# A change to a kernel

A Trainium2 kernel in raw Bass. Each change is traced through the code before it is run; then its result is given, and at the end why.

## The inputs

The reference program's inputs, by name, type and shape:

~~~text
L0_attn_a_x: float32 [16, 256, 128]
L0_attn_a_Wq: float32 [128, 128]
L0_attn_a_bq: float32 [128]
L0_attn_a_Wk: float32 [128, 128]
L0_attn_a_bk: float32 [128]
L0_attn_a_Wv: float32 [128, 128]
L0_attn_a_bv: float32 [128]
L0_attn_b_w_tor: float32 [128, 128]
L0_attn_b_b_tor: float32 [128]
L0_attn_b_in_proj_w: float32 [384, 128]
L0_attn_b_in_proj_b: float32 [384]
L0_attn_b_out_w: float32 [128, 128]
L0_attn_b_out_b: float32 [128]
L0_ffn_Wr: float32 [128, 8]
L0_ffn_Wg: float32 [8, 128, 512]
L0_ffn_Wu: float32 [8, 128, 512]
L0_ffn_Wd: float32 [8, 512, 128]
~~~

## The kernel

This version passes the check below. Parts that the changes do not touch are left out, as marked.

~~~python
from contextlib import ExitStack
import numpy as np
import concourse.bass as bass
from concourse import mybir
F32 = mybir.dt.float32
F32R = mybir.dt.float32r
BF16 = mybir.dt.bfloat16
I32 = mybir.dt.int32
U32 = mybir.dt.uint32
ALU = mybir.AluOpType
ACT = mybir.ActivationFunctionType
X = mybir.AxisListType.X
P = 128
ROWS, POSITIONS, D = 16, 256, 128
TOKENS = ROWS * POSITIONS
# ... lines 16 to 20 left out
TB = BATCH * P
# ... lines 22 to 33 left out
ROW = D + 6
def constants():
    c = np.zeros((P, C_END), np.float32)
    p = np.arange(P)
    c[:, C_IDENT:C_UPPER] = np.eye(P)
    c[:, C_UPPER:C_BIAS] = p[:, None] < p[None, :]
    key = np.arange(32)
    same = (p[:, None] // 16) % 2 == key[None, :] // 16
    turn = (key[None, :] % 16 - p[:, None] % 16) % 16
    near = (turn == 0).astype(np.float32) + (turn == 1) + (turn == 15)
    c[:, C_BIAS:C_EYE] = np.where(same, near, np.float32(-1e30))
    c[:, C_EYE:C_EXPERT] = p[:, None] % 32 == key[None, :]
    c[:, C_EXPERT:C_BASE] = np.arange(EXPERTS)
    c[:, C_BASE:C_STEP] = np.arange(EXPERTS) * REGION
    c[:, C_STEP:C_ROOT] = np.arange(STEPS)
    c[:, C_ROOT] = -0.5
    c[:, C_TOKEN:C_TAIL] = 2 * (np.arange(TILES) * P + p[:, None])
    c[:, C_TAIL:C_HEAD] = 2 * (TOKENS + np.arange(EXPERTS + SPARE) * P + p[:, None])
    c[:, C_HEAD:C_END] = (p[:, None] % 32) // HD == np.arange(4)
    return c
class Signal:
    def __init__(self, sem, per=1):
        self.sem, self.per = sem, per
    def start(self, eng):
        eng.sem_inc(self.sem, 2 * self.per)
    def wait(self, eng, n, part=None):
        eng.wait_ge(self.sem, n * self.per + (2 * self.per + (self.per if part is None else part)))
    def before(self, eng, n, back):
        eng.wait_ge(self.sem, n * self.per + (3 - back) * self.per)
def settle(k, eng):
    eng.sem_inc(k.idle, 1)
def emptied(eng, sem, n, s, per):
    if s >= 2:
        eng.wait_ge(sem, (n - s % 2) * (per // 2))
def loop(eng, step, first, unroll, passes, end):
    for t in range(first):
        step(t, t)
    if passes:
        with eng.Fori(0, passes) as i:
            for v in range(unroll):
                step(i * unroll + (first + v), first + v)
    for t in range(first + unroll * passes, end):
        step(t, t)
class Kernel:
    pass
def allocate(nc, ctx):
    k = Kernel()
    k.nc = nc
    def sb(name, shape, dt=F32):
        return ctx.enter_context(nc.sbuf_tensor(name, shape, dt))
    k.idle = ctx.enter_context(nc.semaphore("idle"))
    k.used = []
    k.clearing = set()
    def sem(name):
        num = next(n for n in nc.free_semaphores if n not in k.clearing)
        k.used.append(nc.alloc_semaphore(name, num=num))
        return k.used[-1]
    k.sem = sem
    k.wide = [ctx.enter_context(nc.psum_tensor(f"wide{i}", [P, 1024], F32)) for i in range(4)]
    k.bank = [k.wide[i // 2][:, i % 2 * 512:(i % 2 + 1) * 512] for i in range(8)]
    k.stream = sb("stream", [P, TILES, ROW])
    k.const = sb("const", [P, C_END])
    k.ident = k.const[:, C_IDENT:C_UPPER]
    k.upper = sb("upper", [P, P], BF16)
    k.ones = sb("ones", [P, P], BF16)
    k.tails = sb("tails", [P, EXPERTS, ROW])
    k.step_expert = sb("step_expert", [P, STEPS])
    k.table = sb("table", [1, STEPS + BEHIND, 2], I32)
    k.wqk = [sb("wqk_a", [P, 2, D]), sb("wqk_b", [P, 2, D])]
    k.kbias = [sb("kbias_a", [P, 4]), sb("kbias_b", [P, 4])]
    k.eye, k.torus = sb("eye", [P, 32], BF16), sb("torus", [P, 32], BF16)
    k.region = sb("region", [P, EXPERTS], BF16)
    k.wv = [sb("wv_a", [P, D]), sb("wv_b", [P, D])]
    k.wout = sb("wout", [P, D])
    k.wr = sb("wr", [P, EXPERTS])
    k.cols = sb("cols", [P, 4])
    k.rows = sb("rows", [P, D])
    k.offset = sb("offset", [P, D], BF16)
    k.warm = sb("warm", [1, 8])
    k.wgu = sb("wgu", [P, EXPERTS, 2, 2, HIDDEN], F32R)
    k.wd = sb("wd", [P, EXPERTS, CHUNKS, D])
    return k
def crossed(ap, n, tiles):
    return ap.rearrange("(s b m t) c -> m b s (t c)", s=ROWS, b=8, t=tiles)[bass.ds(n, 1)].rearrange("m b s x -> (m b) s x")
def make_table(k, dve, r, ps):
    nc = k.nc
    links = [0]
    def then(ins):
        ins.then_inc(r.table_sem, 1)
        links[0] += 1
        dve.wait_ge(r.table_sem, links[0])
    dve.wait_ge(r.totals, 1)
    then(nc.vector.tensor_copy(r.count_i[:, :], ps[:, 0:EXPERTS]))
    then(nc.vector.tensor_scalar(r.tiles_i[:, :], r.count_i[:, :], P - 1, None, ALU.add))
    then(nc.vector.tensor_scalar(r.tiles_i[:, :], r.tiles_i[:, :], 7, None, ALU.arith_shift_right))
    then(nc.vector.tensor_copy(r.tiles_f[:, :], r.tiles_i[:, :]))
    nc.vector.tensor_scalar(r.jump[:, :], r.tiles_f[:, :], -float(P), float(REGION), ALU.mult, ALU.add)
    then(nc.vector.tensor_tensor_scan(r.upto[:, :], r.tiles_f[:, :], k.tails[:, 0, 0:EXPERTS], 0.0, ALU.add, ALU.add))
    steps = k.const[:, C_STEP:C_ROOT]
    wide = [P, STEPS, EXPERTS]
    then(nc.vector.tensor_tensor(r.past[:, :, :], steps.unsqueeze(2).to_broadcast(wide),
                                 r.upto[:, :].unsqueeze(1).to_broadcast(wide), ALU.is_ge))
    then(nc.vector.tensor_reduce(k.step_expert[:, :], r.past[:, :, :], X, ALU.add))
    then(nc.vector.tensor_tensor(r.past[:, :, :], r.past[:, :, :], r.jump[:, :].unsqueeze(1).to_broadcast(wide), ALU.mult))
    then(nc.vector.tensor_reduce(r.row_f[:, :], r.past[:, :, :], X, ALU.add))
    then(nc.vector.scalar_tensor_tensor(r.row_f[:, :], steps, float(P), r.row_f[:, :], ALU.mult, ALU.add))
    nc.vector.tensor_copy(k.table[:, 0:STEPS, 0], r.row_f[0:1, :])
    nc.vector.memset(r.capped, 0.0)
    then(nc.vector.memset(k.table[:, STEPS:, 0], 0))
    then(nc.vector.tensor_scalar(r.capped[:, BEHIND:BEHIND + STEPS], k.step_expert[0:1, :], float(EXPERTS - 1), None, ALU.min))
    nc.vector.scalar_tensor_tensor(k.table[:, :, 1], r.capped[:, 0:STEPS + BEHIND], float(EXPERTS),
                                   r.capped[:, BEHIND:STEPS + 2 * BEHIND], ALU.mult, ALU.add)
def counted(k, tag, *names):
    return [k.sem(f"{tag}_{x}") for x in names]
def first_layer(k, d):
    nc = k.nc
    tag = "la"
    BLK = 64
    (stat, moments, rooted, part_rooted, normed, turned, copied, q_ready, q_out, k_ready, k_out, v_ready, v_out) = counted(
        k, tag, "stat", "moments", "rooted", "part_rooted", "normed", "turned", "copied", "q_ready", "q_out", "k_ready",
        "k_out", "v_ready", "v_out")
    scored, peaked, shifted, risen, flat, flat_copied, mixed, mixed_copied, flipped, inverted, divided, based, summed = counted(
        k, tag, "scored", "peaked", "shifted", "risen", "flat", "flat_copied", "mixed", "mixed_copied", "flipped",
        "inverted", "divided", "based", "summed")
    (stat2, moments2, rooted2, part_rooted2, normed2, turned2, copied2, logits, taken, topped, indexed, hot_there, picked,
     seen_there, ranked, spotted, placed) = counted(
        k, tag, "stat2", "moments2", "rooted2", "part_rooted2", "normed2", "turned2", "copied2", "logits", "taken", "topped",
        "indexed", "hot", "picked", "seen", "ranked", "spotted", "placed")
    (staged0, staged1, staged2, staged3, weights_high, weights_low, wd_loaded, sent, kept, tails, totals, table_sem, gap, risen2, cleared,
     o_cleared, weighed) = counted(
        k, tag, "staged0", "staged1", "staged2", "staged3", "weights_high", "weights_low", "wd_loaded", "sent", "kept", "tails", "totals", "table",
        "gap", "risen2", "cleared", "o_cleared", "weighed")
    staged = (staged0, staged1, staged2, staged3)
    (fold_loaded, const_there, emptied_rows, prepared, folded, bias_there, bias_spread, bias_folded, spares, evened, evened_sum,
     parted, warm_there, unfolded, gap_scaled, ones_there) = counted(
        k, tag, "fold_loaded", "const_there", "emptied_rows", "prepared", "folded", "bias_there", "bias_spread", "bias_folded",
        "spares", "evened", "evened_sum", "parted", "warm_there", "unfolded", "gap_scaled", "ones_there")
    x_loaded = counted(k, tag, *(f"x{c}" for c in range(QUADS)))
    TORUS, Q, K, V = 2, 3, 4, 5
    FOLD_LOADS = 7
    psS = k.wide[0:2]
    psP, psO, psX = k.bank[4:6], k.bank[6], k.bank[7]
    with ExitStack() as ctx:
        sb = lambda name, shape, dt=F32: ctx.enter_context(nc.sbuf_tensor(f"{tag}_{name}", shape, dt))
        two = lambda name, shape, dt=F32: [sb(f"{name}{u}", shape, dt) for u in range(2)]
        stats, mom, root_in, rstd, nmr = (two(x, s) for x, s in (
            ("stats", [P, BATCH, 6]), ("mom", [P, BATCH, 2]), ("root_in", [P, 2, BATCH]), ("rstd", [P, BATCH]), ("nmr", [P, BATCH])))
        stats2, mom2, root_in2 = (two(x, s) for x, s in (
            ("stats2", [P, BATCH, 6]), ("mom2", [P, BATCH, 2]), ("root_in2", [P, 2, BATCH])))
        norm = sb("norm", [P, BATCH, D])
        x2T = sb("x2T", [P, TB])
        xT, qT = two("xT", [P, TB]), sb("qT", [P, TB])
        kz = two("kz", [P, 4, TB])
        stand = two("stand", [P, BATCH, 2, 8, 2 * (HD + 1)])
        prob = two("prob", [P, 2, 2 * TB])
        probT = [[[sb(f"probT{u}{gp}{w}", [P, TB]) for w in range(2)] for gp in range(2)] for u in range(2)]
        most = two("most", [P, HEADS])
        side = sb("side", [P, TB])
        inv = sb("inv", [P, 2 * HEADS])
        mix = two("mix", [P, 2, D])
        logit = sb("logit", [P, BATCH, EXPERTS])
        top = two("top", [P, BATCH, 8])
        index = sb("index", [P, BATCH, 8], U32)
        hot = two("hot", [P, BATCH, TOPK, EXPERTS])
        both = two("both", [P, BATCH + 1, EXPERTS], BF16)
        spot = sb("spot", [P, BATCH, TOPK, EXPERTS])
        place = sb("place", [P, TILES, TOPK], U32)
# ... lines 201 to 215 left out
        psF, psB, psE, psQ0 = psP[1], k.bank[2][:, 0:4], k.bank[2][:, 4:4 + EXPERTS], k.bank[3]
        block = ctx.enter_context(nc.Block(no_gpsimd_drain=True))
        @block.sync
        def _(sp):
# ... lines 220 to 253 left out
            for e in range(0, EXPERTS, 2):
                end = sp.value_load(r.count_i[0:1, e:e + 1], min_val=0, max_val=TOKENS)
                sp.dma_start(d.routed[bass.ds(end + e * REGION, P), :], k.tails[:, e, :]).then_inc(tails, 16)
# ... lines 257 to 261 left out
        def _(pool):
# ... lines 263 to 267 left out
            def root1(c):
                u = c % 2
                pool.wait_ge(moments, c + 1)
                nc.gpsimd.tensor_scalar(root_in[u][:, 0, :], mom[u][:, :, 1], EPS, None, ALU.add)
# ... lines 272 to 279 left out
            def root2(c):
# ... lines 281 to 283 left out
                nc.gpsimd.tensor_scalar(root_in2[u][:, 0, :], mom2[u][:, :, 1], EPS, None, ALU.add)
# ... lines 285 to 290 left out
            def bias_values(c):
# ... lines 292 to 294 left out
                nc.gpsimd.tensor_tensor(tile, tile, k.rows[:, :].unsqueeze(1).to_broadcast([P, BATCH, D]), ALU.add)\
                    .then_inc(based, 1)
            def residual(p):
# ... lines 298 to 300 left out
                nc.gpsimd.tensor_tensor(tile, mix[p % 2][:, :, :], tile, ALU.add).then_inc(summed, 1)
# ... lines 302 to 306 left out
            def dispatch(t):
# ... lines 308 to 311 left out
                for j in range(TOPK):
                    pool.indirect_dma_start(d.routed[:, :], bass.IndirectOffsetOnAxis(ap=place[:, t, j:j + 1], axis=0),
# ... lines 314 to 342 left out
        def _(pe):
# ... lines 344 to 361 left out
            def turn_x(c):
# ... lines 363 to 365 left out
                elif c == 1:
                    pe.wait_ge(copied, 1)
                for t in range(BATCH):
                    last = nc.tensor.transpose(psP[0][:, t * P:(t + 1) * P], norm[:, t, :], k.ident)
                last.then_inc(turned, 1)
            def project_k(c):
                pe.wait_ge(copied, c + 1)
# ... lines 373 to 378 left out
                nc.tensor.matmul(psX[:, :], k.wqk[0][:, 1, :], xT[c % 2][:, :], start=True, stop=True).then_inc(k_ready, 1)
            def project_q(c):
                if c >= 1:
                    pe.wait_ge(k_out, c + 1)
                nc.tensor.matmul(psX[:, :] if c else psQ0, k.wqk[0][:, 0, :], xT[c % 2][:, :], start=True, stop=True)\
                    .then_inc(q_ready, 1)
            def project_v(c):
# ... lines 386 to 389 left out
                for tb in range(2 * BATCH):
                    for cls in range(2):
                        last = nc.tensor.matmul(
                            psX[BLK * cls:BLK * (cls + 1), tb * 64:(tb + 1) * 64], xT[c % 2][:, tb * BLK:(tb + 1) * BLK],
                            k.wv[0][:, cls * 64:(cls + 1) * 64], start=True, stop=True, tile_position=(0, BLK * cls))
                last.then_inc(v_ready, 1)
            def turn_x2(c):
# ... lines 397 to 400 left out
                for t in range(BATCH):
                    last = nc.tensor.transpose(psP[0][:, t * P:(t + 1) * P], k.stream[:, c * BATCH + t, 0:D], k.ident)
# ... lines 403 to 445 left out
            def turn(p, gp, w):
# ... lines 447 to 452 left out
                if gp == 0 and w == 0:
                    c = p // 2
                    if p % 2 == 0:
                        pe.wait_ge(copied, min(c + 2, QUADS))
                    elif c >= 2:
                        pe.wait_ge(copied2, c - 1)
                for i in range(4):
                    at = ((i // 2 * 2 + w) * 4 + i % 2 * 2) * BLK
                    last = nc.tensor.transpose(psP[w][:, i * P:(i + 1) * P], prob[p % 2][:, gp, at:at + P], k.ident)
# ... lines 462 to 536 left out
        def _(dve):
# ... lines 538 to 598 left out
            def route(c):
# ... lines 600 to 617 left out
                nc.vector.tensor_tensor(both[u][:, 0:BATCH, :], hot[u][:, :, 0, :], hot[u][:, :, 1, :], ALU.add).then_inc(picked, 1)
            def count(c):
# ... lines 620 to 623 left out
                with nc.allow_low_precision(reason="whole numbers up to 64"):
                    nc.vector.tensor_reduce(both[1 - u][:, BATCH, :], both[u][:, :, :].rearrange("p t e -> p e t"), X, ALU.add)\
# ... lines 626 to 638 left out
            def find_places(c):
                u = c % 2
                dve.wait_ge(weighed, 3 * c + 3)
                nc.vector.scalar_tensor_tensor(k.stream[:, c * BATCH:(c + 1) * BATCH, D + 3], rise[u][:, :], -1.0,
                                               k.stream[:, c * BATCH:(c + 1) * BATCH, D + 2], ALU.add, ALU.mult)
                dve.wait_ge(spotted, c + 1)
                with nc.allow_low_precision(reason="one term of each sum is not zero, a whole number"):
                    nc.vector.tensor_reduce(place[:, c * BATCH:(c + 1) * BATCH, :], spot[:, :, :, :], X, ALU.add)\
                        .then_inc(placed, 1)
            def weigh(c):
                u = c % 2
                dve.wait_ge(risen2, c + 1)
                nc.vector.tensor_scalar(total[u][:, :], rise[u][:, :], 1.0, None, ALU.add).then_inc(weighed, 1)
# ... lines 652 to 656 left out
            def take_row():
                dve.wait_ge(bias_folded, 1)
                nc.vector.tensor_tensor(row[:, :], row[:, :], psF[:, 3 * D:4 * D], ALU.add).then_inc(parted, 1)
# ... lines 660 to 694 left out
            nc.vector.tensor_tensor(bias[:, :], psB[:, 2:3], cols[:, V:V + 1], ALU.add).then_inc(bias_there, 1)
            nc.vector.tensor_tensor(k.cols[:, 3:4], psB[:, 1:2], cols[:, K:K + 1], ALU.add).then_inc(bias_there, 1)
            nc.vector.tensor_scalar(k.cols[:, 2:3], psB[:, 0:1], cols[:, Q:Q + 1], SCALE, ALU.add, ALU.mult)
# ... lines 698 to 749 left out
        def _(act):
# ... lines 751 to 766 left out
            def out_xT(c):
# ... lines 768 to 770 left out
                nc.scalar.activation(xT[c % 2][:, :], psP[0], ACT.Copy).then_inc(copied, 1)
# ... lines 772 to 784 left out
            def out_v(c):
# ... lines 786 to 790 left out
                for cls in range(2):
                    half = slice(BLK * cls, BLK * (cls + 1))
                    last = nc.scalar.activation(
                        stand[c % 2][half, :, :, :, cls * (HD + 1):cls * (HD + 1) + HD].rearrange("p t b i e -> p (t b) i e"),
                        psX[half, :].rearrange("p (t i e) -> p t i e", i=8, e=HD), ACT.Copy)
                last.then_inc(v_out, 1)
            def out_x2T(c):
# ... lines 798 to 800 left out
                nc.scalar.activation(x2T[:, :], psP[0], ACT.Copy).then_inc(copied2, 1)
# ... lines 802 to 804 left out
            def out_flat(p, gp, w):
# ... lines 806 to 808 left out
                nc.scalar.activation(probT[p % 2][gp][w][:, :], psP[w], ACT.Copy).then_inc(flat_copied, 1)
            def out_side(p):
# ... lines 811 to 813 left out
                nc.scalar.activation(side[:, :], psO, ACT.Copy).then_inc(mixed_copied, 1)
# ... lines 815 to 817 left out
            def weight_high(s):
                act.wait_ge(staged[s % 4], 16 * (s // 4 + 1))
                nc.scalar.activation(k.wgu[:, s // 2, s % 2, 0, :], stage[s % 4][:, :], ACT.Copy).then_inc(weights_high, 1)
# ... lines 821 to 864 left out
            for e in range(1, EXPERTS, 2):
                end = act.value_load(r.count_i[0:1, e:e + 1], min_val=0, max_val=TOKENS)
                act.dma_start(d.routed[bass.ds(end + e * REGION, P), :], k.tails[:, e, :]).then_inc(tails, 16)
def second_layer(k, d):
# ... lines 869 to 871 left out
    (stat, moments, rooted, part_rooted, normed, turned, copied, q_ready, q_out, k_ready, k_out, v_ready, v_out) = counted(
        k, tag, "stat", "moments", "rooted", "part_rooted", "normed", "turned", "copied", "q_ready", "q_out", "k_ready",
# ... lines 874 to 877 left out
    back, back_copied, mapped, summed, half_joined, joined, cleared, o_cleared = counted(
        k, tag, "back", "back_copied", "mapped", "summed", "half_joined", "joined", "cleared", "o_cleared")
# ... lines 880 to 887 left out
    psP, psO, psX = k.bank[4:6], k.bank[6], k.bank[7]
    with ExitStack() as ctx:
# ... lines 890 to 898 left out
        xT, qT = two("xT", [P, TB]), sb("qT", [P, TB])
# ... lines 900 to 909 left out
        mixT = sb("mixT", [P, TB])
# ... lines 911 to 930 left out
        def _(sp):
# ... lines 932 to 941 left out
            for e in range(0, EXPERTS, 2):
                end = sp.value_load(r.count_i[0:1, e:e + 1], min_val=0, max_val=TOKENS)
                sp.dma_start(d.routed[bass.ds(end + e * REGION, P), :], k.tails[:, e, :]).then_inc(tails, 16)
            sp.wait_ge(tails, 16 * EXPERTS)
        @block.gpsimd
        def _(pool):
# ... lines 948 to 951 left out
            def root1(c):
                u = c % 2
                pool.wait_ge(moments, c + 1)
                nc.gpsimd.tensor_scalar(root_in[u][:, 0, :], mom[u][:, :, 1], EPS, None, ALU.add)
# ... lines 956 to 963 left out
            def root2(c):
# ... lines 965 to 967 left out
                nc.gpsimd.tensor_scalar(root_in2[u][:, 0, :], mom2[u][:, :, 1], EPS, None, ALU.add)
# ... lines 969 to 974 left out
            def dispatch(t):
# ... lines 976 to 981 left out
                for j in range(TOPK):
                    pool.indirect_dma_start(d.routed[:, :], bass.IndirectOffsetOnAxis(ap=place[:, t, j:j + 1], axis=0),
# ... lines 984 to 998 left out
        def _(pe):
# ... lines 1000 to 1005 left out
            def turn_x(c):
# ... lines 1007 to 1009 left out
                elif c >= 1:
                    pe.wait_ge(copied, c)
                for t in range(BATCH):
                    last = nc.tensor.transpose(psP[0][:, t * P:(t + 1) * P], norm[:, t, :], k.ident)
                last.then_inc(turned, 1)
            def project_k(c):
                pe.wait_ge(copied, c + 1)
# ... lines 1017 to 1020 left out
                nc.tensor.matmul(psX[:, :], k.wqk[1][:, 1, :], xT[c % 2][:, :], start=True, stop=True).then_inc(k_ready, 1)
            def project_q(c):
                pe.wait_ge(k_out, c + 1)
                nc.tensor.matmul(psX[:, :], k.wqk[1][:, 0, :], xT[c % 2][:, :], start=True, stop=True).then_inc(q_ready, 1)
            def project_v(c):
# ... lines 1026 to 1028 left out
                for tb in range(4 * BATCH):
                    for j in range(4):
                        last = nc.tensor.matmul(
                            psX[BLK * j:BLK * (j + 1), tb * 32:(tb + 1) * 32], xT[c % 2][:, tb * BLK:(tb + 1) * BLK],
                            k.wv[1][:, j * 32:(j + 1) * 32], start=True, stop=True, tile_position=(0, BLK * j))
                last.then_inc(v_ready, 1)
            def turn_x2(c):
# ... lines 1036 to 1040 left out
                for t in range(BATCH):
                    last = nc.tensor.transpose(psP[1][:, t * P:(t + 1) * P], k.stream[:, c * BATCH + t, 0:D], k.ident)
                last.then_inc(turned2, 1)
            def route_logits(c):
                pe.wait_ge(copied2, c + 1)
                pe.wait_ge(flat_copied, min(4 * (c + 2) + 4, 4 * QUADS))
                for t in range(BATCH):
                    last = nc.tensor.matmul(psP[1][:, t * EXPERTS:(t + 1) * EXPERTS], x2T[:, t * P:(t + 1) * P], k.wr[:, :],
                                            start=True, stop=True)
                last.then_inc(logits, 1)
            def route_ranks(c):
# ... lines 1052 to 1054 left out
                out = psP[1][:, 0:BATCH * EXPERTS].rearrange("p (t e) -> p t e", e=EXPERTS)
# ... lines 1056 to 1084 left out
            def turn(c, gp, w):
                pe.wait_ge(risen, 2 * c + gp + 1)
                if gp == 0 and w == 0:
                    if c + 2 < QUADS:
                        pe.wait_ge(copied, c + 3)
# ... lines 1090 to 1105 left out
                for i in range(4):
                    at = i // 2 * 512 + (2 * w + i % 2) * P
                    last = nc.tensor.transpose(psP[w][:, i * P:(i + 1) * P], prob[:, gp, at:at + P], k.ident)
# ... lines 1109 to 1131 left out
            def turn_back(c):
# ... lines 1133 to 1136 left out
                for t in range(BATCH):
                    last = nc.tensor.transpose(psP[0][:, t * P:(t + 1) * P], mix[c % 2][:, t, :], k.ident)
                last.then_inc(back, 1)
            def map_out(c):
                pe.wait_ge(back_copied, c + 1)
                nc.tensor.matmul(psP[0].rearrange("p (t c) -> p t c", c=D), k.ones[:, :],
                                 k.offset[:, :].unsqueeze(1).to_broadcast([P, BATCH, D]), start=True, stop=False)
                for t in range(BATCH):
                    last = nc.tensor.matmul(psP[0][:, t * P:(t + 1) * P], mixT[:, t * P:(t + 1) * P], k.wout[:, :],
# ... lines 1146 to 1193 left out
        def _(dve):
# ... lines 1195 to 1202 left out
            def join(c):
# ... lines 1204 to 1206 left out
                nc.vector.tensor_tensor(tile, kept[:, c, :, :], outs[c % 2][:, :, 0:D], ALU.add).then_inc(half_joined, 1)
                dve.wait_ge(half_joined, c + 1)
                nc.vector.tensor_tensor(tile, tile, outs[c % 2][:, :, D:2 * D], ALU.add).then_inc(joined, 1)
# ... lines 1210 to 1257 left out
            def add_map(c):
                dve.wait_ge(mapped, c + 1)
                tile = k.stream[:, c * BATCH:(c + 1) * BATCH, 0:D]
                nc.vector.tensor_tensor(tile, psP[0].rearrange("p (t c) -> p t c", c=D), tile, ALU.add).then_inc(summed, 1)
            def take(c):
                dve.wait_ge(logits, c + 1)
                nc.vector.tensor_copy(logit[:, :, :], psP[1][:, 0:BATCH * EXPERTS].rearrange("p (t e) -> p t e", e=EXPERTS))\
                    .then_inc(taken, 1)
            def route(c):
# ... lines 1267 to 1284 left out
                nc.vector.tensor_tensor(both[u][:, 0:BATCH, :], hot[u][:, :, 0, :], hot[u][:, :, 1, :], ALU.add).then_inc(picked, 1)
            def count(c):
# ... lines 1287 to 1290 left out
                with nc.allow_low_precision(reason="whole numbers up to 64"):
                    nc.vector.tensor_reduce(both[1 - u][:, BATCH, :], both[u][:, :, :].rearrange("p t e -> p e t"), X, ALU.add)\
                        .then_inc(seen_there, 1)
            def scale_gap(c):
                u = c % 2
                dve.wait_ge(rooted2, c + 1)
                dve.wait_ge(gap, c + 1)
                nc.vector.tensor_tensor(less[u][:, :], less[u][:, :], k.stream[:, c * BATCH:(c + 1) * BATCH, D + 4], ALU.mult)\
                    .then_inc(gap_scaled, 1)
            def spot_ranks(c):
                u = c % 2
                dve.wait_ge(ranked, c + 1)
                rank = psP[1][:, 0:BATCH * EXPERTS].rearrange("p (t e) -> p t e", e=EXPERTS)
                nc.vector.tensor_tensor(spot[:, :, :, :], hot[u][:, :, :, :],
                                        rank.unsqueeze(2).to_broadcast([P, BATCH, TOPK, EXPERTS]), ALU.mult).then_inc(spotted, 1)
            def find_places(c):
                u = c % 2
                dve.wait_ge(weighed, 3 * c + 3)
                nc.vector.scalar_tensor_tensor(k.stream[:, c * BATCH:(c + 1) * BATCH, D + 3], rise[u][:, :], -1.0,
                                               k.stream[:, c * BATCH:(c + 1) * BATCH, D + 2], ALU.add, ALU.mult)
                dve.wait_ge(spotted, c + 1)
                with nc.allow_low_precision(reason="one term of each sum is not zero, a whole number"):
                    nc.vector.tensor_reduce(place[:, c * BATCH:(c + 1) * BATCH, :], spot[:, :, :, :], X, ALU.add)\
                        .then_inc(placed, 1)
            def weigh(c):
                u = c % 2
                dve.wait_ge(risen2, c + 1)
                nc.vector.tensor_scalar(total[u][:, :], rise[u][:, :], 1.0, None, ALU.add).then_inc(weighed, 1)
                dve.wait_ge(weighed, 3 * c + 1)
                nc.vector.reciprocal(total[u][:, :], total[u][:, :]).then_inc(weighed, 1)
                dve.wait_ge(weighed, 3 * c + 2)
                nc.vector.tensor_scalar(k.stream[:, c * BATCH:(c + 1) * BATCH, D + 2], total[u][:, :], DEPTH_SCALE, None, ALU.mult)\
                    .then_inc(weighed, 1)
            for c in range(-5, QUADS + 4):
                if 0 <= c < QUADS:
                    peak(c, 0)
                if 0 <= c - 4 < QUADS:
                    spot_ranks(c - 4)
                    weigh(c - 4)
                    find_places(c - 4)
                if 0 <= c - 3 < QUADS:
                    add_map(c - 3)
                if 0 <= c - 2 < QUADS:
                    divide(c - 2, 0)
                if 0 <= c - 3 < QUADS:
                    measure2(c - 3)
                if 0 <= c - 4 < QUADS:
                    count(c - 4)
                if 0 <= c < QUADS:
                    shift(c, 0)
                if 0 <= c + 4 < QUADS:
                    measure1(c + 4)
                if 0 <= c - 2 < QUADS:
                    divide(c - 2, 1)
                if 0 <= c < QUADS:
                    peak(c, 1)
                if 0 <= c - 3 < QUADS:
                    take(c - 3)
                if 0 <= c + 5 < QUADS:
                    join(c + 5)
                if 0 <= c - 3 < QUADS:
                    route(c - 3)
                if 0 <= c < QUADS:
                    shift(c, 1)
                if 0 <= c - 3 < QUADS:
                    scale_gap(c - 3)
            make_table(k, dve, r, psX)
        @block.scalar
        def _(act):
            nc.scalar.activation(k.warm[:, 4:8], k.warm[:, 0:4], ACT.Exp)
            def normalise1(c):
                u = c % 2
                act.wait_ge(rooted, c + 1)
                if c >= 1:
                    act.wait_ge(turned, c)
                for t in range(BATCH):
                    last = nc.scalar.activation(norm[:, t, :], k.stream[:, c * BATCH + t, 0:D], ACT.Identity,
                                                bias=nmr[u][:, t:t + 1], scale=rstd[u][:, t:t + 1])
                last.then_inc(normed, 1)
            def out_xT(c):
                act.wait_ge(turned, c + 1)
                if c >= 2:
                    act.wait_ge(v_ready, c - 1)
                nc.scalar.activation(xT[c % 2][:, :], psP[0], ACT.Copy).then_inc(copied, 1)
            def out_q(c):
                act.wait_ge(q_ready, c + 1)
                if c >= 1:
                    act.wait_ge(scored, 2 * c)
                nc.scalar.activation(qT[:, :], psX, ACT.Identity, bias=k.cols[:, 2:3]).then_inc(q_out, 1)
            def out_k(c):
                act.wait_ge(k_ready, c + 1)
                if c >= 2:
                    act.wait_ge(scored, 2 * (c - 1))
                for j in range(4):
                    last = nc.scalar.activation(kz[c % 2][:, j, :], psX, ACT.Identity, bias=k.kbias[1][:, j:j + 1],
                                                scale=k.const[:, C_HEAD + j:C_HEAD + j + 1])
                last.then_inc(k_out, 1)
            def out_v(c):
                act.wait_ge(v_ready, c + 1)
                if c >= 2:
                    act.wait_ge(mixed, 2 * (c - 1))
                for j in range(4):
                    rows = slice(BLK * j, BLK * (j + 1))
                    last = nc.scalar.activation(
                        stand[c % 2][rows, :, :, :, j * (HD + 1):j * (HD + 1) + HD].rearrange("p t b i e -> p (t b) i e"),
                        psX[rows, :].rearrange("p (t i e) -> p t i e", i=4, e=HD), ACT.Copy)
                last.then_inc(v_out, 1)
            def out_x2T(c):
                act.wait_ge(turned2, c + 1)
                if c >= 1:
                    act.wait_ge(logits, c)
                nc.scalar.activation(x2T[:, :], psP[1], ACT.Copy).then_inc(copied2, 1)
            def out_back(c):
                act.wait_ge(back, c + 1)
                if c >= 1:
                    act.wait_ge(mapped, c)
                nc.scalar.activation(mixT[:, :], psP[0], ACT.Copy).then_inc(back_copied, 1)
            def rise_up(c, gp):
                act.wait_ge(shifted, 2 * c + gp + 1)
                nc.scalar.activation(prob[:, gp, :], prob[:, gp, :], ACT.Exp).then_inc(risen, 1)
            def out_flat(c, gp, w):
                act.wait_ge(flat, 4 * c + 2 * gp + w + 1)
                if c >= 1 and w == 0 and gp == 0:
                    act.wait_ge(mixed, 2 * c - 1)
                if c >= 1 and w == 1 and gp == 1:
                    act.wait_ge(mixed, 2 * c)
                nc.scalar.activation(probT(c, gp, w)[:, :], psP[w], ACT.Copy).then_inc(flat_copied, 1)
            def out_side(c, w):
                o = 2 * c + w
                act.wait_ge(mixed, o + 1)
                if o >= 1:
                    act.wait_ge(flipped, o)
                nc.scalar.activation(side[:, :], psO, ACT.Copy).then_inc(mixed_copied, 1)
            def rise_gap(c):
                act.wait_ge(gap_scaled, c + 1)
                nc.scalar.activation(rise[c % 2][:, :], less[c % 2][:, :], ACT.Exp).then_inc(risen2, 1)
            act.wait_ge(cleared, 2)
            for c in range(-3, QUADS + 3):
                if 0 <= c < QUADS:
                    rise_up(c, 0)
                if 0 <= c + 2 < QUADS:
                    out_xT(c + 2)
                if 0 <= c < QUADS:
                    out_v(c)
                    out_flat(c, 0, 0)
                    out_flat(c, 0, 1)
                if 0 <= c - 1 < QUADS:
                    out_side(c - 1, 0)
                if 0 <= c - 3 < QUADS:
                    rise_gap(c - 3)
                if 0 <= c - 2 < QUADS:
                    out_back(c - 2)
                if 0 <= c < QUADS:
                    rise_up(c, 1)
                if 0 <= c + 2 < QUADS:
                    out_k(c + 2)
                if 0 <= c + 3 < QUADS:
                    normalise1(c + 3)
                if 0 <= c - 2 < QUADS:
                    out_x2T(c - 2)
                if 0 <= c - 1 < QUADS:
                    out_side(c - 1, 1)
                if 0 <= c < QUADS:
                    out_flat(c, 1, 0)
                if 0 <= c + 2 < QUADS:
                    out_q(c + 2)
                if 0 <= c < QUADS:
                    out_flat(c, 1, 1)
            act.wait_ge(table_sem, 1)
            for e in range(1, EXPERTS, 2):
                end = act.value_load(r.count_i[0:1, e:e + 1], min_val=0, max_val=TOKENS)
                act.dma_start(d.routed[bass.ds(end + e * REGION, P), :], k.tails[:, e, :]).then_inc(tails, 16)
def experts(k, d, layer):
    nc = k.nc
    tag = "ab"[layer]
    sem = lambda name, per=1: Signal(k.sem(f"moe_{tag}_{name}"), per)
    turned, high, low, gated, upped, glowing, hidden = (sem(x) for x in ("turned", "high", "low", "gated", "upped", "glowing", "hidden"))
    crossed, crossed_copied, downed, out_ready = sem("crossed"), sem("crossed_copied"), sem("downed"), sem("out_ready")
    loaded = [k.sem(f"moe_{tag}_loaded{u}") for u in range(4)]
    placed, weighed, normed = sem("placed"), sem("weighed"), sem("normed")
    stored = [k.sem(f"moe_{tag}_stored{u}") for u in range(2)]
    psG, psU = k.bank[0:2], k.bank[2:4]
    psH, psX, psY = k.bank[4], k.bank[5:7], k.bank[7]
    FIRST, PASSES = 4, (STEPS - 6) // 4
    with ExitStack() as ctx:
        sb = lambda name, shape, dt=F32: ctx.enter_context(nc.sbuf_tensor(f"moe_{tag}_{name}", shape, dt))
        rows = [sb(f"rows{u}", [P, ROW]) for u in range(4)]
        place = [sb(f"place{u}", [P, 1], U32) for u in range(4)]
        other = [sb(f"other{u}", [P, 1]) for u in range(4)]
        weight = [sb(f"weight{u}", [P, 1]) for u in range(4)]
        hi = [sb(f"hi{u}", [P, P], F32R) for u in range(2)]
        lo = [sb(f"lo{u}", [P, P], F32R) for u in range(2)]
        glow = [sb(f"glow{u}", [P, HIDDEN]) for u in range(2)]
        hid = [sb(f"hid{u}", [P, HIDDEN]) for u in range(2)]
        hidT = [sb(f"hidT{u}", [P, HIDDEN]) for u in range(2)]
        out = [sb(f"out{u}", [P, D]) for u in range(2)]
        block = ctx.enter_context(nc.Block(no_gpsimd_drain=True))
        @block.sync
        def _(sp):
            def step(n, s):
                row = sp.value_load(k.table[0:1, bass.ds(n, 1), 0:1].rearrange("p a c -> p (a c)"), min_val=0, max_val=REGION_ROWS - P)
                if s >= 4:
                    weighed.before(sp, n, 4)
                    settle(k, sp)
                u = s % 4
                sp.dma_start(rows[u][:, :], d.routed[bass.ds(row, P), :]).then_inc(loaded[u], 16)
            loop(sp, step, FIRST, 4, PASSES, STEPS)
        @block.gpsimd
        def _(pool):
            def step(n, s):
                u = s % 2
                out_ready.wait(pool, n)
                settle(k, pool)
                pool.indirect_dma_start(d.expert[:, :], bass.IndirectOffsetOnAxis(ap=place[s % 4][:, 0:1], axis=0),
                                        out[u][:, :], None).then_inc(stored[u], 16)
            loop(pool, step, FIRST, 4, PASSES, STEPS)
            for u in range(2):
                pool.wait_ge(stored[u], 16 * ((STEPS + 1 - u) // 2))
        @block.tensor
        def _(pe):
            for x in (turned, gated, upped, crossed, downed):
                x.start(pe)
            def turn(n, s):
                u = s % 2
                normed.wait(pe, n)
                low.before(pe, n, 2)
                nc.tensor.transpose(psX[u][:, 0:P], rows[s % 4][:, 0:D], k.ident).then_inc(turned.sem, 1)
            def experts_of(n):
                both = pe.value_load(k.table[0:1, bass.ds(n, 1), 1:2].rearrange("p a c -> p (a c)"),
                                     min_val=0, max_val=EXPERTS * EXPERTS - 1)
                return both % EXPERTS, both // EXPERTS
            def up(n, s, e):
                u = s % 2
                w = lambda j, part: k.wgu[:, bass.ds(e, 1), j, part, :].rearrange("p a c -> p (a c)")
                low.wait(pe, n)
                for j, (ps, done) in enumerate(((psG, gated), (psU, upped))):
                    for i, (x, part) in enumerate(((hi, 0), (hi, 1), (lo, 0))):
                        last = nc.tensor.matmul(ps[u][:, :], x[u][:, :], w(j, part), start=i == 0, stop=i == 2)
                    last.then_inc(done.sem, 1)
            def cross(n, s):
                u = s % 2
                hidden.wait(pe, n)
                crossed_copied.before(pe, n, 1)
                for c in range(CHUNKS):
                    last = nc.tensor.transpose(psH[:, c * P:(c + 1) * P], hid[u][:, c * P:(c + 1) * P], k.ident)
                last.then_inc(crossed.sem, 1)
            def down(n, s, e):
                u = s % 2
                crossed_copied.wait(pe, n)
                out_ready.before(pe, n, 1)
                for c in range(CHUNKS):
                    last = nc.tensor.matmul(psY[:, 0:D], hidT[u][:, c * P:(c + 1) * P],
                                            k.wd[:, bass.ds(e, 1), c, :].rearrange("p a c -> p (a c)"),
                                            start=c == 0, stop=c == CHUNKS - 1)
                last.then_inc(downed.sem, 1)
            def keep_warm(times):
                for _ in range(times):
                    nc.tensor.matmul(psY.rearrange("p (t c) -> p t c", c=P), k.ones[:, :],
                                     k.ones[:, :].unsqueeze(1).to_broadcast([P, CHUNKS, P]), start=True, stop=True)
            keep_warm(6)
            turn(0, 0)
            turn(1, 1)
            keep_warm(3)
            def step(n, s):
                if 2 <= s + 1 < STEPS:
                    turn(n + 1, s + 1)
                if 2 <= s < STEPS + 2:
                    cross(n - 2, s - 2)
                raised, lowered = experts_of(n)
                if BEHIND <= s:
                    down(n - BEHIND, s - BEHIND, lowered)
                if s < STEPS:
                    up(n, s, raised)
            loop(pe, step, FIRST, 4, PASSES, STEPS + BEHIND)
        @block.scalar
        def _(act):
            nc.scalar.activation(k.warm[:, 4:8], k.warm[:, 0:4], ACT.Silu)
            for x in (high, glowing, crossed_copied, normed):
                x.start(act)
            def normalise(n, s):
                row = rows[s % 4]
                act.wait_ge(loaded[s % 4], (n - s % 4) * 4 + 16)
                nc.scalar.activation(row[:, 0:D], row[:, 0:D], ACT.Identity, bias=row[:, D + 5:D + 6], scale=row[:, D + 4:D + 5])\
                    .then_inc(normed.sem, 1)
            def halve(n, s):
                u = s % 2
                turned.wait(act, n)
                nc.scalar.activation(hi[u][:, :], psX[u][:, 0:P], ACT.Copy).then_inc(high.sem, 1)
            normalise(0, 0)
            normalise(1, 1)
            halve(0, 0)
            halve(1, 1)
            normalise(2, 2)
            def step(n, s):
                if s < STEPS:
                    gated.wait(act, n)
                    nc.scalar.activation(glow[s % 2][:, :], psG[s % 2][:, :], ACT.Silu).then_inc(glowing.sem, 1)
                if s + 2 < STEPS:
                    halve(n + 2, s + 2)
                if s >= 1:
                    m, u = n - 1, (s - 1) % 2
                    crossed.wait(act, m)
                    nc.scalar.activation(hidT[u][:, :], psH[:, :], ACT.Copy).then_inc(crossed_copied.sem, 1)
# ... lines 1594 to 1597 left out
        def _(dve):
# ... lines 1599 to 1604 left out
            def find_places(n, s):
                v = s % 4
                turned.wait(dve, n)
                if s >= 4:
                    dve.wait_ge(stored[s % 2], (n - s % 2) * 8 - 16)
                settle(k, dve)
                nc.vector.scalar_tensor_tensor(other[v][:, :], rows[v][:, D + 1:D + 2], k.step_expert[:, bass.ds(n, 1)],
                                               rows[v][:, D + 3:D + 4], ALU.not_equal, ALU.mult)
                nc.vector.scalar_tensor_tensor(place[v][:, :], rows[v][:, D + 1:D + 2], k.step_expert[:, bass.ds(n, 1)],
                                               rows[v][:, D:D + 1], ALU.not_equal, ALU.add).then_inc(placed.sem, 1)
            def weigh(n, s):
                v = s % 4
                placed.wait(dve, n)
                nc.vector.tensor_tensor(weight[v][:, :], other[v][:, :], rows[v][:, D + 2:D + 3], ALU.add).then_inc(weighed.sem, 1)
            def give(n, s):
                u = s % 2
                downed.wait(dve, n)
                emptied(dve, stored[u], n, s, 16)
# ... lines 1623 to 1639 left out
def combine(k, d):
# ... lines 1641 to 1643 left out
    stored = k.sem("join_stored")
    with ExitStack() as ctx:
# ... lines 1646 to 1651 left out
        def give(eng, n):
            eng.wait_ge(joined, n + 1)
            eng.dma_start(crossed(d.out, n, BATCH), sums[:, n, :, :].rearrange("p t c -> p (t c)"))\
                .then_inc(stored, 16)
        @block.sync
        def _(sp):
# ... lines 1658 to 1661 left out
            sp.wait_ge(stored, 16 * QUADS)
        @block.scalar
        def _(act):
# ... lines 1665 to 1668 left out
            act.wait_ge(stored, 16 * QUADS)
        @block.vector
        def _(dve):
            for n in range(QUADS):
                dve.wait_ge(loaded[n], 16)
                nc.vector.tensor_tensor(sums[:, n, :, :], k.stream[:, n * BATCH:(n + 1) * BATCH, 0:D], outs[n][:, :, 0:D], ALU.add)\
                    .then_inc(half_joined, 1)
                dve.wait_ge(half_joined, n + 1)
                nc.vector.tensor_tensor(sums[:, n, :, :], sums[:, n, :, :], outs[n][:, :, D:2 * D], ALU.add).then_inc(joined, 1)
# ... lines 1678 to 1691 left out
def kernel(**inputs):
# ... lines 1693 to 1727 left out
    return _np.asarray(r.results[0]["out"]).reshape(ROWS, POSITIONS, D)
~~~

## The check

Each version is built for the chip and then run in the instruction-level simulator with its race detector on. The run must end, and the outputs must be finite and agree with the reference within bounds. A version can fail by a data race, a semaphore race, a deadlock, NaN or inf, wrong values, a read of memory that it has not written, or a refusal by the build. The simulator fills memory that was never written with NaN and refuses most reads of bytes that still belong to an earlier tile. The race detector takes semaphore waits and drains, with what follows from them, as order. Queue order serves between TensorE's matmuls and transposes, except in the row-tile case below; on another engine it does not order a compute instruction's write after an earlier compute instruction's read, whatever the distance. It also counts as data races, when nothing orders them, two engines on one PSUM bank and 32-partition quadrant, reads included; two matmuls from different row tiles of one tiling mode into one bank and quadrant; and two Pool instructions in which different Q7 cores both read or both write the same 16 partitions, the cores being counted from each operand's start partition. A wait on an engine's compute instruction covers its earlier compute instructions. Most reads of SBUF or PSUM bytes last written under another tensor's name are refused, padding included.

## Change 1, to the kernel above

~~~diff
--- before.py
+++ after.py
@@ -1502,7 +1502,7 @@
                 out_ready.wait(pool, n)
                 settle(k, pool)
                 pool.indirect_dma_start(d.expert[:, :], bass.IndirectOffsetOnAxis(ap=place[s % 4][:, 0:1], axis=0),
-                                        out[u][:, :], None).then_inc(stored[u], 16)
+                                        out[u][:, :], None, compute_op=ALU.add).then_inc(stored[u], 16)
             loop(pool, step, FIRST, 4, PASSES, STEPS)
             for u in range(2):
                 pool.wait_ge(stored[u], 16 * ((STEPS + 1 - u) // 2))
~~~

### Trace

1. The diff has one hunk, in `experts`, Pool block, `step`. The scatter from `out[u]` into rows of `d.expert` named by `place[s % 4]` gains `compute_op=ALU.add`. Touched: the DRAM tensor `d.expert`, now read as well as written. The index, `out[u]`, the semaphore `stored[u]` and its increment of 16 stay the same. No PSUM, shape or SBUF size changes.

2. Is the operation legal for its issuer? The DMA is issued by `pool.indirect_dma_start`, which is the software descriptor path. The Trainium skill's DMA page ties per-element accumulate during DMA to that path. `out = [sb(f"out{u}", [P, D]) ...]` defaults to F32. The declaration of `d.expert` is left out, but `outs[...][:, :, 0:D]` is added to F32 stream data, and nothing printed shows a cast. No build refusal is visible.

3. Do the counts still balance? There is one scatter per step, with `.then_inc(stored[u], 16)`. For n = 0, 2, 4 `stored[0]` gets 16, 32, 48; odd n feed `stored[1]`. `find_places` at n = 4 waits for 4*8 - 16 = 16 on `stored[0]`, which covers scatter 0. At n = 5 it waits for (5-1)*8 - 16 = 16 on `stored[1]`, which covers scatter 1. `emptied(dve, stored[u], n, s, 16)` at n = 2 waits for 2*8 = 16, and at n = 3 for (3-1)*8 = 16. The end waits `16 * ((STEPS + 1 - u) // 2)`. The operation does not change the increment, so no hang and no new semaphore race follows.

4. Can two accumulates meet on one row? Scatters n-1 and n may be in flight together: `give` of step n waits only for scatter n-2. The skill's DMA page warns that an accumulate reads its destination and writes it later with nothing held in between, so shared rows would now matter. The index is `rows[v][:, D:D+1]` plus the result of `not_equal`. The base is `2 * (np.arange(TILES) * P + p[:, None])` for tokens, so token 0 owns rows 0 and 1, token 1 owns rows 2 and 3, token 4095 owns rows 8190 and 8191. The comparison of column D+1 with the step's expert selects one of the two slots, and a token goes to two different experts. Filler rows start at `2 * (TOKENS + ...)` = 8192 and have their own bases per partition and expert. Within a layer, rows of real tokens are therefore named once. How spare rows are laid out by later lines is partly left out; the printed bases are distinct. No certain race follows.

5. What does the accumulate read at its first trip? In layer 0, step 0, partition p reads the F32 values at `d.expert[place[0][p], :]`, adds `out[0][p, :]` and writes the sum. Who wrote those bytes before? `first_layer` writes DRAM at `d.routed` in `dispatch` and with the tail DMAs (`d.routed[bass.ds(end + e * REGION, P), :]`). No printed line writes `d.expert` outside this scatter, and the previous plain scatter needed no initial value. Some setup lines and the tensor's declaration are left out, so a hidden fill cannot be excluded; the printed code gives none. Step 4 shows that each row is named once per layer, so step 0, a middle step and the last step all read unwritten rows in layer 0.

6. What value follows? Never-written memory holds NaN, and NaN + x is NaN. Each token's two rows become NaN after layer 0. `join` in `second_layer` adds `outs[c % 2][:, :, 0:D]` and then `outs[c % 2][:, :, D:2 * D]` to the kept rows.

7. Would a zero fill at the start close it? `experts(k, d, layer)` uses the same `d.expert` for `tag = "ab"[layer]`, and its index base again covers rows 0 to 8191. In layer 1 every token row still holds the layer 0 expert result. The accumulate would give old + new, possibly with the two slots paired differently, and `combine` adds `outs[n][:, :, 0:D]` and `outs[n][:, :, D:2 * D]` to the stream. The output would be finite and wrong. A pass would require zeros in each accumulated token row before its accumulate, in both layers, and no printed line does that. A zero fill only at the start moves the failure from NaN to wrong values.

8. Weighing. The opcode is allowed and the semaphores are intact; a race on shared rows is only a possibility that the index construction speaks against. The certain fault is the new read of the destination. It is met first in layer 0, where the rows were never written and hold NaN; the stale sum in layer 1 comes later. The forecast is NaN from the first expert scatter, with wrong values as the alternative if hidden lines clear the tensor once, and a refused unwritten read as the lesser alternative.

Verdict before the run: it produces NaN or inf (chance of passing: 2 in 100).

### Result

The version produced NaN or inf.

~~~text
NonfiniteError: expert_out has 131072 nan elements, 100%
~~~

## Trying a fix

Steps 5 and 6 found this fault: the accumulate reads `d.expert` rows that nothing has set, so the message reports 131072 nan elements, 100%, for `expert_out`. Step 7 adds that layer 1 needs zeros again; clearing each step's indexed rows just before its accumulate serves both layers.

~~~diff
--- before.py
+++ after.py
@@ -1470,4 +1470,6 @@
     placed, weighed, normed = sem("placed"), sem("weighed"), sem("normed")
     stored = [k.sem(f"moe_{tag}_stored{u}") for u in range(2)]
+    emptied_rows = [k.sem(f"moe_{tag}_emptied_rows{u}") for u in range(2)]
+    zero_there = k.sem(f"moe_{tag}_zero_there")
     psG, psU = k.bank[0:2], k.bank[2:4]
     psH, psX, psY = k.bank[4], k.bank[5:7], k.bank[7]
@@ -1476,4 +1478,5 @@
         sb = lambda name, shape, dt=F32: ctx.enter_context(nc.sbuf_tensor(f"moe_{tag}_{name}", shape, dt))
         rows = [sb(f"rows{u}", [P, ROW]) for u in range(4)]
+        zero = sb("zero", [P, D])
         place = [sb(f"place{u}", [P, 1], U32) for u in range(4)]
         other = [sb(f"other{u}", [P, 1]) for u in range(4)]
@@ -1498,7 +1501,13 @@
         @block.gpsimd
         def _(pool):
+            nc.gpsimd.memset(zero[:, :], 0.0).then_inc(zero_there, 1)
+            pool.wait_ge(zero_there, 1)
             def step(n, s):
                 u = s % 2
                 out_ready.wait(pool, n)
+                settle(k, pool)
+                pool.indirect_dma_start(d.expert[:, :], bass.IndirectOffsetOnAxis(ap=place[s % 4][:, 0:1], axis=0),
+                                        zero[:, :], None).then_inc(emptied_rows[u], 16)
+                pool.wait_ge(emptied_rows[u], (n - u) * 8 + 16)
                 settle(k, pool)
                 pool.indirect_dma_start(d.expert[:, :], bass.IndirectOffsetOnAxis(ap=place[s % 4][:, 0:1], axis=0),
~~~

Each accumulate now adds to zeros that have landed, in both layers. The waits on `emptied_rows[u]` ask for 16, 32, 48 at successive steps of one parity, and the next increment follows the wait. `stored[u]` keeps its counts. Risks are 512 more bytes per partition, three more semaphores per call, hidden semaphore clearing, and a detector that treats concurrent accumulates on distinct rows as a race. The small additions make a pass likely. Chance of passing: 80 in 100.

The patched version passed the check.

The run confirms that indexed rows, zeroed first, are enough; it was not on a chip. The patch cures the fault and keeps the accumulate. Pool now waits inside each step for the zeros to land. The zero write could be issued once `placed` covers the step, before `out_ready.wait(pool, n)`; that order was not run. That `expert_out` shows rows of `d.expert` is likely; the declaration is left out. No hunk was run alone.

## Why change 1 failed

The rule that decides the case is the Trainium skill's, on its DMA page: an accumulating DMA reads its destination and writes it later. The NaN fill comes from the check, and the missing writer from the printed code. Before the change the plain scatter was itself the first write and needed no initial value.

A chip would be harmed too (not run): the sum would include whatever the bytes of `d.expert` held.

The trace in hindsight. The forecast was right, by the real cause. Steps 5 and 6 decided it. The recounts agree: `find_places` waits for 16 at n = 4 and n = 5, token 4095 owns rows 8190 and 8191, and filler rows begin at 8192. Step 5 rested partly on left-out setup lines; the NaN result settles that no finite fill covers what was reported. Step 4 left the layout of spare rows open, and no printed line settles it. The stale layer 1 sum of step 7 was not tested by any run: the patched version zeroes the indexed rows in each call of `experts`.

To carry over. When a DMA store or scatter gains an accumulate operation, look for a write of every destination row before the first use, and again before each reuse of the same tensor, such as a second layer, unless the sum is meant to include what the rows already hold.
